# How the layer-0 attention slots are interleaved with the expert tiles in the shared step list

A Trainium2 kernel in raw Bass, reviewed for correctness before it was run.

## The reference

~~~python
import numpy as np
import jax
import jax.numpy as jnp
def _softmax(x, axis=-1):
    return jax.nn.softmax(x, axis=axis)
def _gelu(x):
    return jax.nn.gelu(x, approximate=True)
def _silu(x):
    return jax.nn.silu(x)
def _sigmoid(x):
    return jax.nn.sigmoid(x)
def _layernorm(x, axis=-1, eps=1e-05):
    m = jnp.mean(x, axis=axis, keepdims=True)
    v = jnp.var(x, axis=axis, keepdims=True)
    return (x - m) / jnp.sqrt(v + eps)
def _scatter_add(tgt, idx, src, axis=0):
    return tgt.at[idx].add(src)
def _segment_sum(src, seg, n):
    return jax.ops.segment_sum(src, seg, n)
kernel_name = 'mk_prb_d2_jaxref_r8_11617e'
def setup_inputs(seed: int=0):
    np.random.seed(seed)
    _w = jnp.asarray
    def _L0_attn_setup():
        import jax, jax.numpy as jnp
        import numpy as np
        N_HEAD = 16
        N_KV = 4
        N_EMBD = 256
        HEAD_DIM = N_EMBD // N_HEAD
        GROUP = N_HEAD // N_KV
        key = jax.random.key(seed)
        ks = jax.random.split(key, 5)
        B, S = (2, 256)
        scale = 0.02
        return {'x': jax.random.normal(ks[0], (B, S, N_EMBD), dtype=jnp.float32), 'Wq': jax.random.normal(ks[1], (N_EMBD, N_EMBD), dtype=jnp.float32) * scale, 'Wk': jax.random.normal(ks[2], (N_EMBD, N_EMBD // GROUP), dtype=jnp.float32) * scale, 'Wv': jax.random.normal(ks[3], (N_EMBD, N_EMBD // GROUP), dtype=jnp.float32) * scale, 'Wo': jax.random.normal(ks[4], (N_EMBD, N_EMBD), dtype=jnp.float32) * scale}
    _L0_attn_in = _L0_attn_setup()
    def _L0_ffn_setup():
        import jax, jax.numpy as jnp
        import numpy as np
        E, K = (16, 4)
        C, H = (256, 448)
        B, T = (2, 64)
        STD = 0.02
        key = jax.random.key(seed)
        ks = jax.random.split(key, 5)
        x = jax.random.normal(ks[0], (B, T, C), jnp.float32)
        W_up = jax.random.normal(ks[1], (E, H, C), jnp.float32) * STD
        W_gate = jax.random.normal(ks[2], (E, H, C), jnp.float32) * STD
        W_down = jax.random.normal(ks[3], (E, C, H), jnp.float32) * STD
        gate_inp = jax.random.normal(ks[4], (E, C), jnp.float32) * STD
        return {'x': x, 'W_up': W_up, 'W_gate': W_gate, 'W_down': W_down, 'gate_inp': gate_inp}
    _L0_ffn_in = _L0_ffn_setup()
    def _L1_attn_setup():
        import jax, jax.numpy as jnp
        import numpy as np
        B, T, C, H = (4, 512, 256, 16)
        Dh = C // H
        def _feature_map(x):
            return jax.nn.elu(x) + 1.0
        key = jax.random.key(seed)
        ks = jax.random.split(key, 7)
        s = 0.02
        return {'x': jax.random.normal(ks[0], (B, T, C), dtype=jnp.float32), 'cos': jax.random.uniform(ks[1], (T, Dh), dtype=jnp.float32), 'sin': jax.random.uniform(ks[2], (T, Dh), dtype=jnp.float32), 'Wq': jax.random.normal(ks[3], (C, C), dtype=jnp.float32) * s, 'Wk': jax.random.normal(ks[4], (C, C), dtype=jnp.float32) * s, 'Wv': jax.random.normal(ks[5], (C, C), dtype=jnp.float32) * s, 'Wo': jax.random.normal(ks[6], (C, C), dtype=jnp.float32) * s}
    _L1_attn_in = _L1_attn_setup()
    def _L1_ffn_setup():
        import jax, jax.numpy as jnp
        import numpy as np
        B, S, DIM = (2, 256, 256)
        INTER = 128
        E = 8
        K = 2
        N_SHARED = 1
        ROUTE_SCALE = 1.0
        key = jax.random.key(seed)
        ks = jax.random.split(key, 8)
        s_in = 1.0 / np.sqrt(DIM)
        s_hid = 1.0 / np.sqrt(INTER)
        return {'x': jax.random.normal(ks[0], (B, S, DIM), dtype=jnp.float32), 'gate_w': jax.random.normal(ks[1], (E, DIM), dtype=jnp.float32) * s_in, 'w1': jax.random.normal(ks[2], (E, INTER, DIM), dtype=jnp.float32) * s_in, 'w2': jax.random.normal(ks[3], (E, DIM, INTER), dtype=jnp.float32) * s_hid, 'w3': jax.random.normal(ks[4], (E, INTER, DIM), dtype=jnp.float32) * s_in, 'ws1': jax.random.normal(ks[5], (N_SHARED * INTER, DIM), dtype=jnp.float32) * s_in, 'ws2': jax.random.normal(ks[6], (DIM, N_SHARED * INTER), dtype=jnp.float32) * s_hid, 'ws3': jax.random.normal(ks[7], (N_SHARED * INTER, DIM), dtype=jnp.float32) * s_in}
    _L1_ffn_in = _L1_ffn_setup()
    _d = {'L0_attn_x': _L0_attn_in['x'], 'L0_attn_Wq': _L0_attn_in['Wq'], 'L0_attn_Wk': _L0_attn_in['Wk'], 'L0_attn_Wv': _L0_attn_in['Wv'], 'L0_attn_Wo': _L0_attn_in['Wo'], 'L0_ffn_W_up': _L0_ffn_in['W_up'], 'L0_ffn_W_gate': _L0_ffn_in['W_gate'], 'L0_ffn_W_down': _L0_ffn_in['W_down'], 'L0_ffn_gate_inp': _L0_ffn_in['gate_inp'], 'L1_attn_cos': _L1_attn_in['cos'], 'L1_attn_sin': _L1_attn_in['sin'], 'L1_attn_Wq': _L1_attn_in['Wq'], 'L1_attn_Wk': _L1_attn_in['Wk'], 'L1_attn_Wv': _L1_attn_in['Wv'], 'L1_attn_Wo': _L1_attn_in['Wo'], 'L1_ffn_gate_w': _L1_ffn_in['gate_w'], 'L1_ffn_w1': _L1_ffn_in['w1'], 'L1_ffn_w2': _L1_ffn_in['w2'], 'L1_ffn_w3': _L1_ffn_in['w3'], 'L1_ffn_ws1': _L1_ffn_in['ws1'], 'L1_ffn_ws2': _L1_ffn_in['ws2'], 'L1_ffn_ws3': _L1_ffn_in['ws3']}
    _x0 = _d['L0_attn_x']
    _d['L0_attn_x'] = jax.random.normal(jax.random.fold_in(jax.random.key(seed), 1), (2, 512, 256), dtype=_x0.dtype)
    del _x0
    return _d
def reference(L0_attn_x, L0_attn_Wq, L0_attn_Wk, L0_attn_Wv, L0_attn_Wo, L0_ffn_W_up, L0_ffn_W_gate, L0_ffn_W_down, L0_ffn_gate_inp, L1_attn_cos, L1_attn_sin, L1_attn_Wq, L1_attn_Wk, L1_attn_Wv, L1_attn_Wo, L1_ffn_gate_w, L1_ffn_w1, L1_ffn_w2, L1_ffn_w3, L1_ffn_ws1, L1_ffn_ws2, L1_ffn_ws3):
    def _L0_attn_ref(x, Wq, Wk, Wv, Wo):
        import jax, jax.numpy as jnp
        import numpy as np
        N_HEAD = 16
        N_KV = 4
        N_EMBD = 256
        HEAD_DIM = N_EMBD // N_HEAD
        GROUP = N_HEAD // N_KV
        B, S, _ = x.shape
        scale = HEAD_DIM ** (-0.5)
        q = (x @ Wq).reshape(B, S, N_KV, GROUP, HEAD_DIM)
        k = (x @ Wk).reshape(B, S, N_KV, HEAD_DIM)
        v = (x @ Wv).reshape(B, S, N_KV, HEAD_DIM)
        scores = jnp.einsum('bqkgd,bskd->bkgqs', q, k) * scale
        causal = jnp.triu(jnp.ones((S, S), dtype=bool), k=1)
        scores = jnp.where(causal, jnp.finfo(scores.dtype).min, scores)
        attn = jax.nn.softmax(scores, axis=-1)
        out = jnp.einsum('bkgqs,bskd->bqkgd', attn, v)
        out = out.reshape(B, S, N_EMBD)
        return out @ Wo
    def _L0_ffn_ref(x, W_up, W_gate, W_down, gate_inp):
        import jax, jax.numpy as jnp
        import numpy as np
        E, K = (16, 4)
        C, H = (256, 448)
        B, T = (2, 64)
        STD = 0.02
        b, t, c = x.shape
        xf = x.reshape(b * t, c)
        logits = xf @ gate_inp.T
        topv, topi = jax.lax.top_k(logits, K)
        w = jax.nn.softmax(topv.astype(jnp.float32), axis=-1).astype(x.dtype)
        n = xf.shape[0]
        dense_w = jnp.zeros((n, E), x.dtype).at[jnp.arange(n)[:, None], topi].set(w)
        u = jnp.einsum('nc,ehc->neh', xf, W_up)
        g = jnp.einsum('nc,ehc->neh', xf, W_gate)
        h = jax.nn.silu(g) * u
        y = jnp.einsum('neh,ech,ne->nc', h, W_down, dense_w)
        return y.reshape(b, t, c)
    def _L1_attn_ref(x, cos, sin, Wq, Wk, Wv, Wo):
        import jax, jax.numpy as jnp
        import numpy as np
        B, T, C, H = (4, 512, 256, 16)
        Dh = C // H
        def _feature_map(x):
            return jax.nn.elu(x) + 1.0
        b, t, c = x.shape
        h, dh = (H, c // H)
        def proj(W):
            y = jnp.einsum('btc,oc->bto', x, W)
            return y.reshape(b, t, h, dh).transpose(0, 2, 1, 3)
        q = _feature_map(proj(Wq))
        k = _feature_map(proj(Wk))
        v = proj(Wv)
        kv = jnp.einsum('bhtd,bhte->bhde', k, v)
        z = 1.0 / (jnp.einsum('bhtd,bhd->bht', q, k.sum(axis=2)) + 1e-06)
        out = jnp.einsum('bhtd,bhde,bht->bhte', q, kv, z)
        out = out.transpose(0, 2, 1, 3).reshape(b, t, c)
        return jnp.einsum('btc,oc->bto', out, Wo)
    def _L1_ffn_ref(x, gate_w, w1, w2, w3, ws1, ws2, ws3):
        import jax, jax.numpy as jnp
        import numpy as np
        B, S, DIM = (2, 256, 256)
        INTER = 128
        E = 8
        K = 2
        N_SHARED = 1
        ROUTE_SCALE = 1.0
        shape = x.shape
        xf = x.reshape(-1, DIM)
        scores = jax.nn.softmax(xf @ gate_w.T, axis=-1)
        weights, idx = jax.lax.top_k(scores, K)
        weights = weights * ROUTE_SCALE
        h = jnp.einsum('td,eid->eti', xf, w1)
        g = jax.nn.silu(h) * jnp.einsum('td,eid->eti', xf, w3)
        eo = jnp.einsum('eti,edi->etd', g, w2)
        comb = jnp.einsum('tke,tk->te', jax.nn.one_hot(idx, E, dtype=xf.dtype), weights)
        y = jnp.einsum('etd,te->td', eo, comb)
        z = jax.nn.silu(xf @ ws1.T) * (xf @ ws3.T) @ ws2.T
        return (y + z).reshape(shape)
    x = L0_attn_x
    xn = _layernorm(x, axis=-1)
    x = x + _L0_attn_ref(xn, L0_attn_Wq, L0_attn_Wk, L0_attn_Wv, L0_attn_Wo) + _L0_ffn_ref(xn, L0_ffn_W_up, L0_ffn_W_gate, L0_ffn_W_down, L0_ffn_gate_inp)
    xn = _layernorm(x, axis=-1)
    x = x + _L1_attn_ref(xn, L1_attn_cos, L1_attn_sin, L1_attn_Wq, L1_attn_Wk, L1_attn_Wv, L1_attn_Wo) + _L1_ffn_ref(xn, L1_ffn_gate_w, L1_ffn_w1, L1_ffn_w2, L1_ffn_w3, L1_ffn_ws1, L1_ffn_ws2, L1_ffn_ws3)
    return x
_drawn_inputs = setup_inputs
def setup_inputs(seed=0):
    import zlib
    import numpy as np
    out = dict(_drawn_inputs(seed))
    spreads = {}
    factors = {'L0_attn_Wq': 8.0,
     'L0_attn_Wk': 7.896,
     'L0_attn_Wv': 3.094,
     'L0_attn_Wo': 3.219,
     'L0_ffn_W_up': 3.334,
     'L0_ffn_W_gate': 3.113,
     'L0_ffn_W_down': 3.161,
     'L0_ffn_gate_inp': 3.601,
     'L1_attn_Wq': 8.0,
     'L1_attn_Wk': 8.0,
     'L1_attn_Wv': 8.0,
     'L1_attn_Wo': 8.0}
    for name, (base, spread) in spreads.items():
        noise = np.random.default_rng([zlib.crc32(name.encode()), seed]).standard_normal(out[name].shape)
        drawn = base * np.exp(spread * noise) if base else spread * noise
        out[name] = jnp.asarray(drawn.astype(out[name].dtype))
    for name, factor in factors.items():
        out[name] = (out[name] * factor).astype(out[name].dtype)
    return out
~~~

## The kernel before

This version passed the check below.

Parts that the change does not touch are left out, as marked.

~~~python
from contextlib import ExitStack
import concourse.bass as bass
from concourse import mybir
F32 = mybir.dt.float32
F32R = mybir.dt.float32r
BF16 = mybir.dt.bfloat16
I32 = mybir.dt.int32
U32 = mybir.dt.uint32
ALU = mybir.AluOpType
ACT = mybir.ActivationFunctionType
AX = mybir.AxisListType
P = 128
D = 256
CC = D // P
BANK = 512
NEG = -3.0e38
EPS_LN = 1e-5
XBUF = 4
YBUF = 4
EARLY = 8
class Moe:
    SHIFT = 9
    def __init__(self, tag, experts, choices, hidden, tokens, ring):
        self.tag = tag
        self.E = experts
        self.K = choices
        self.H = hidden
        self.HP = 112 if hidden % P else P
        self.HB = hidden // self.HP
        self.NT = tokens // P
        self.tiles = (tokens * choices + experts * (P - 1)) // P
        self.ring = ring
        self.reciprocal = (1 << self.SHIFT) // ring + 1
        assert all(e * self.reciprocal >> self.SHIFT == e // ring for e in range(experts))
def at_least(eng, sem, value):
    if not isinstance(value, int) or value > 0:
        eng.wait_ge(sem, value)
def run_tiles(eng, m, parts):
    n = m.tiles
    def written_out(t, first, last):
        parts(m, t, dict(count=t - first, next=t + 1 < min(n, last), half=t % 2, xbuf=(t + 1) % XBUF, ybuf=(t - 2) % YBUF, ug=t < n, hid=1 <= t <= n, row=t + 1 < n,
                         down=2 <= t <= n + 1, gathered=16 * ((t + 1 - EARLY) // XBUF + 1) if t + 1 >= EARLY else 0, stored=16 * ((t - 2) // YBUF)))
    peeled = EARLY
    assert peeled % XBUF == 0 and XBUF == YBUF == 4
    end = peeled + (n - peeled - 1) // 4 * 4
    for t in range(peeled):
        written_out(t, 0, peeled)
    with eng.Fori(peeled, end, 4) as i:
        for u in range(4):
            parts(m, i + u, dict(count=u, next=u < 3, half=u % 2, xbuf=(u + 1) % XBUF, ybuf=(u - 2) % YBUF, ug=True, hid=True, row=True, down=True,
                                 gathered=i * 4 - EARLY * 4 + 16 * ((u + 1) // XBUF + 1), stored=i * 4 + 16 * ((u - 2) // YBUF)))
    for t in range(end, n + 2):
        written_out(t, end, n)
def mixed_steps(m, groups, tps):
    rest = []
    for step in range(-2, groups + 1):
        for i in range(16):
            slot = []
            if step + 2 < groups:
                slot.append(("score", step + 2, i))
            if 0 <= step < groups:
                slot.append(("prob", step, i))
                if i % 4 == 2 and i > 4:
                    slot.append(("value", step, i // 4 - 1))
            if step >= 1:
                if i == 1:
                    slot.append(("value", step - 1, tps - 1))
                if i == 6:
                    slot.append(("out", step - 1))
            if i == 4 and 0 <= step + 1 < groups:
                slot.append(("send", step + 1))
            if i == 9 and 0 <= step + 1 < groups:
                slot.append(("fetch", step + 1))
            if i == 1 and 0 <= step + 1 < groups:
                slot.append(("neg", step + 1))
            rest.append(slot)
    items = [("rows", 0)]
    along = (2, 0, 1, 0)
    taken = 0
    for t in range(m.tiles + 1):
        for n, piece in enumerate((([("gate", t)] if t < m.tiles else []) + ([("rows", t + 1)] if t + 1 < m.tiles else []),
                                   [("up", t), ("hidden", t)] if t < m.tiles else [],
                                   [("down", t - 1)] if t else [],
                                   [("turn", t)] if t < m.tiles else [])):
            items += piece
            for slot in rest[taken:taken + along[n]]:
                items += slot
            taken += along[n]
    left = rest[taken:]
    added = 0
    for n, slot in enumerate(left):
        items += slot
        due = max(0, n - 12) * m.NT // (len(left) - 13)
        items += [("add", t) for t in range(added, due)]
        added = max(added, due)
    return items
def group_order(i):
    s, rest = divmod(i, 8)
    pair, qt = divmod(rest, 4)
    return 2 * pair + s, qt
def build(nc, a, out):
    NTOK = a["x"].shape[0]
    NT = NTOK // P
    NB = 2
    S = NTOK // NB
    TPS = S // P
    HD = 16
    KV = 4
    GRP = 4
    G = NB * KV
    SCALE = HD ** -0.5
    m0 = Moe("m0", 16, 4, 448, NTOK, 3)
    m1 = Moe("m1", 8, 2, 128, NTOK, 8)
    m0.wug_dram, m0.wd_dram = a["wug0"], a["wd0"]
    m1.wug_dram, m1.wd_dram = a["wug1"], a["wd1"]
    steps0 = mixed_steps(m0, G, TPS)
    units = [x for x in steps0 if x[0] in ("score", "neg", "out")]
    unit_of = {x: n for n, x in enumerate(units)}
    with ExitStack() as ctx:
        def sb(name, shape, dt=F32):
            return ctx.enter_context(nc.sbuf_tensor(name, shape, dt))
        def sem(name):
            return ctx.enter_context(nc.semaphore(name))
        ps = ctx.enter_context(nc.psum_tensor("ps", [P, 8, BANK], F32))
        ident = sb("ident", [P, P])
        identb = sb("identb", [P, P], BF16)
        onesb = sb("onesb", [P, P], BF16)
        before = sb("before", [P, P], BF16)
        mask_qk = sb("mask_qk", [P, P], BF16)
        mask_kq = sb("mask_kq", [P, P], BF16)
        same_head = sb("same_head", [P, P])
        tokid = sb("tokid", [P, NT])
        iota_p = sb("iota_p", [P, P])
        place = sb("place", [P, 4, NT])
        acc = sb("acc", [P, NT, D])
        xn = sb("xn", [P, NT, D])
        xT = sb("xT", [P, CC, NTOK])
        bn = sb("bn", [P, NT, 6])
        mv = sb("mv", [P, NT, 2])
        rstd = sb("rstd", [P, 4, NT])
        wqo0 = sb("wqo0", [P, 2, CC, D])
        wq0, wo0 = wqo0[:, 0], wqo0[:, 1]
        wk0, wv0 = (sb(n, [P, CC, KV * HD]) for n in ("wk0", "wv0"))
        wq1, wkv1, wo1 = (sb(n, [P, CC, w]) for n, w in (("wq1", D), ("wkv1", 2 * D), ("wo1", D)))
        qa = sb("qa", [P, 8, NTOK], F32R)
        ka = sb("ka", [P, KV, NTOK], F32R)
        vaug = sb("vaug", [P, NT, KV, 2 * HD])
        rowmax = sb("rowmax", [P, G, 16])
        pT = sb("pT", [P, 2, GRP, S])
        oT = sb("oT", [P, 2, S])
        rsum = sb("rsum", [P, 2, TPS, GRP])
        vf = sb("vf", [P, NT, CC, P + 1])
        hl = sb("hl", [P, 2, 2, S], F32R)
        sel = sb("sel", [P, 16, P], F32R)
        nmax = sel[0:16].rearrange("p (w g) n -> p w g n", w=2)
        code = oT[:].rearrange("p a n -> p (a n)")[:, 0:4 * P].rearrange("p (w n) -> p w n", w=4)
        shift = sb("shift", [P, 2, 4])
        one_at = sb("one_at", [P, 3, 4])
        xg = sb("xg", [P, XBUF, D])
        xgT = sb("xgT", [P, 2, CC, P])
        work = sb("work", [P, 3, 2, m0.H])
        th, ga, hh = work[:, 0], work[:, 1], work[:, 2]
        hT = sb("hT", [P, 2, m0.HB, P])
        ysb = vf[:].rearrange("p t c n -> p (t c n)")[:, 0:YBUF * D].rearrange("p (b c) -> p b c", b=YBUF)
        kf = pT[:, 0].rearrange("p j n -> p (j n)").rearrange("p (t c) -> p t c", t=NT)
        qf = pT[:, 1].rearrange("p j n -> p (j n)").rearrange("p (c n) -> p c n", c=CC)
        att = kf
        KVW = P + P // HD
        kvd = oT[:].rearrange("p a n -> p (a n)").rearrange("p (b c n) -> p b c n", b=NB, c=CC)
        den = sb("den", [P, NT, 2, CC, P // HD])
        emin = hT[:].rearrange("p a b n -> p (a b n)").rearrange("p (a n) -> p a n", a=2)
        m0.wug = sb("m0wug", [P, m0.ring, CC, 2, m0.H])
        wd_flat = sb("m0wd", [P, m0.ring * m0.HB * D])
        m0.wd = wd_flat[0:m0.HP].rearrange("p (r b n) -> p r b n", r=m0.ring, b=m0.HB)
        early = wd_flat[:, 0:EARLY * D].rearrange("p (t c) -> p t c", t=EARLY)
        w_flat = m0.wug[:].rearrange("p r c w n -> p (r c w n)")
        at = m1.ring * CC * 2 * m1.H
        m1.wug = w_flat[:, 0:at].rearrange("p (r c w n) -> p r c w n", r=m1.ring, c=CC, w=2)
        m1.wd = xn[:].rearrange("p (r b) n -> p r b n", b=m1.HB)
        ws_ug = w_flat[:, at:at + CC * 2 * m1.H].rearrange("p (c w n) -> p c w n", c=CC, w=2)
        at += CC * 2 * m1.H
        ws_d = w_flat[:, at:at + D]
        assert at + D <= m0.ring * CC * 2 * m0.H and m1.ring * m1.HB == NT
        shT = wqo0[:].rearrange("p w c n -> p (w c n)")
        flat = work[:].rearrange("p a b n -> p (a b n)")
        flat_end = 6 * m0.H
        sh_th, sh_ga = (flat[:, flat_end - n * BANK:flat_end - (n - 1) * BANK] for n in (2, 1))
        for m in (m0, m1):
            t = m.tag
            T = m.tiles
            m.hot_row = flat[:, 0:NT * P].bitcast(BF16).rearrange("p (w t r) -> p w t r", w=2, t=NT)
            at = NT * P
            m.hot_tile = flat[:, at:at + NT * T].rearrange("p (t a) -> p t a", t=NT)
            at += NT * T
            assert at + 2 * NT * T <= flat_end - (2 * BANK if m is m1 else 0)
            m.hot_id = flat[:, at:at + 2 * NT * T].bitcast(BF16).rearrange("p (w h t a) -> p w h t a", w=2, h=2, t=NT)
            m.gate = sb(t + "gate", [P, CC, m.E])
            m.logits = sb(t + "logits", [P, NT, m.E])
            m.best = sb(t + "best", [P, NT, 8])
            m.index = sb(t + "index", [P, NT, 8], U32)
            m.choice = sb(t + "choice", [P, NT, m.K])
            m.weight = sb(t + "weight", [P, NT, 8])
            m.wsum = sb(t + "wsum", [P, 2, NT])
            m.onehot = sb(t + "onehot", [P, m.K, NT, m.E])
            m.member = sb(t + "member", [P, NT, m.E], BF16)
            m.earlier = sb(t + "earlier", [P, NT + 1, m.E], BF16)
            m.cnt = sb(t + "cnt", [P, 4, m.E])
            m.cnti = sb(t + "cnti", [P, 2, m.E], I32)
            m.slot = sb(t + "slot", [P, NT, m.E])
            m.slotk = sb(t + "slotk", [P, m.K, NT])
            m.sloti = sb(t + "sloti", [P, m.K, NT], U32)
            m.cmp = sb(t + "cmp", [1, m.tiles, m.E])
            m.tile_e = sb(t + "tile_e", [1, m.tiles])
            m.tab = sb(t + "tab", [1, 3, m.tiles], I32)
            m.cum = sb(t + "cum", [1, m.E], I32)
            m.split = sb(t + "split", [P, 2, m.K * NT], I32)
            m.splitf = sb(t + "splitf", [P, 2, m.K * NT])
            m.taken = sb(t + "taken", [P, m.tiles], I32)
            m.ids = sb(t + "ids", [P, m.tiles], U32)
            m.dest = sb(t + "dest", [P, m.tiles], U32)
            m.spare = sb(t + "spare", [P, 3, m.tiles])
            m.x_dram = nc.dram_tensor(t + "x", [NTOK, D], F32, kind="Internal").ap()
            m.y_dram = nc.dram_tensor(t + "y", [m.K * NTOK + m.tiles * P, D], F32, kind="Internal").ap()
            m.zbuf = 5 if m is m0 else NT
            m.z = (w_flat if m is m0 else pT[:].rearrange("p a j n -> p (a j n)"))[:, 0:m.zbuf * m.K * D].rearrange(
                "p (b k c) -> p b k c", b=m.zbuf, k=m.K)
            m.w_loaded = sem(t + "w_loaded")
            m.xn_stored = sem(t + "xn_stored")
            m.hot_ready = sem(t + "hot_ready")
            m.hot_used = sem(t + "hot_used")
            m.ids_ready = sem(t + "ids_ready")
            m.lg_ps = sem(t + "lg_ps")
            m.ex_in = sem(t + "ex_in")
            m.ex_out = sem(t + "ex_out")
            m.member_ready = sem(t + "member_ready")
            m.rank_ps = sem(t + "rank_ps")
            m.slots_ready = sem(t + "slots_ready")
            m.tab_ready = sem(t + "tab_ready")
            if m is m1:
                m.early_in = [sem(f"early_in{i}") for i in range(EARLY)]
            m.gathered = [sem(t + f"gathered{i}") for i in range(XBUF)]
            m.x_ps = sem(t + "x_ps")
            m.x_sb = sem(t + "x_sb")
            m.g_ps = sem(t + "g_ps")
            m.u_ps = sem(t + "u_ps")
            m.th_sb = sem(t + "th_sb")
            m.ga_sb = sem(t + "ga_sb")
            m.h_sb = sem(t + "h_sb")
            m.h_ps = sem(t + "h_ps")
            m.hT_sb = sem(t + "hT_sb")
            m.y_ps = sem(t + "y_ps")
            m.y_sb = sem(t + "y_sb")
            m.y_out = [sem(t + f"y_out{i}") for i in range(YBUF)]
            m.back = [sem(t + f"back{i}") for i in range(NT)]
            m.added = sem(t + "added")
        x_in = [sem(f"x_in{i}") for i in range(NB)]
        w_in0, w_in1 = sem("w_in0"), sem("w_in1")
        g_in = sem("g_in")
        ws_in = sem("ws_in")
        const = sem("const")
        pool_c = sem("pool_c")
        dve_c = sem("dve_c")
        var_ready = sem("var_ready")
        std_ready = sem("std_ready")
        xn_ready = sem("xn_ready")
        xT_ps = sem("xT_ps")
        xT_act, xT_dve = sem("xT_act"), sem("xT_dve")
        q_ps, k_ps = sem("q_ps"), sem("k_ps")
        hi_ready, lo_ready = sem("hi_ready"), sem("lo_ready")
        v_ps, v_sb = sem("v_ps"), sem("v_sb")
        sel_ready = sem("sel_ready")
        sel_ps, qk_in = sem("sel_ps"), sem("qk_in")
        s_ps, s_read = sem("s_ps"), sem("s_read")
        nmax_ready = sem("nmax_ready")
        nmax_out = sem("nmax_out")
        nmax_in = sem("nmax_in")
        nmax_dram = nc.dram_tensor("nmax", [G, 2, 16, P], F32, kind="Internal").ap()
        st_ps, p_sb = sem("st_ps"), sem("p_sb")
# ... lines 279 to 295 left out
        N_CONST = 18
# ... lines 297 to 551 left out
        def _(dve):
# ... lines 553 to 592 left out
            def choose(m):
                K, E = m.K, m.E
# ... lines 595 to 626 left out
            def first_slots(m):
                K, E = m.K, m.E
# ... lines 629 to 645 left out
            def tile_experts(m):
                E = m.E
# ... lines 648 to 664 left out
            def place_ids(m, k):
                T = m.tiles
# ... lines 667 to 848 left out
        def _(pe):
# ... lines 850 to 1000 left out
            for kind, *which in steps0:
# ... lines 1002 to 1044 left out
                elif kind == "score":
# ... lines 1046 to 1049 left out
                    L = (qt + 1) * P
# ... lines 1051 to 1181 left out
_ORDER = ["x", "wq0", "wk0", "wv0", "wo0", "gate0", "wug0", "wd0", "wq1", "wkv1", "wo1", "gate1", "wug1", "wd1", "ws_ug", "ws_d"]
def kernel(**inputs):
# ... lines 1184 to 1209 left out
    args = {k: nc.dram_tensor("in_" + k, arrays[k].shape, F32, kind="ExternalInput").ap() for k in _ORDER}
    out = nc.dram_tensor("out", arrays["x"].shape, F32, kind="ExternalOutput").ap()
# ... lines 1212 to 1215 left out
~~~

## The change

`mixed_steps` builds one static list that the engines follow, weaving the layer-0 attention work (score, prob, value, out and the row-maximum traffic) between the gate, up, down and turn pieces of the expert tiles. The change spreads the attention slots evenly, one after each of the four pieces of a tile, instead of two, none, one and none. The aim is a smoother mix for TensorE, with more attention work hidden behind the expert tiles and a shorter attention tail.

~~~diff
--- before.py
+++ after.py
@@ -74,9 +74,9 @@
             if i == 1 and 0 <= step + 1 < groups:
                 slot.append(("neg", step + 1))
             rest.append(slot)
     items = [("rows", 0)]
-    along = (2, 0, 1, 0)
+    along = (1, 1, 1, 1)
     taken = 0
     for t in range(m.tiles + 1):
         for n, piece in enumerate((([("gate", t)] if t < m.tiles else []) + ([("rows", t + 1)] if t + 1 < m.tiles else []),
                                    [("up", t), ("hidden", t)] if t < m.tiles else [],
~~~

## The check

The check is the build for the chip, then a run in the instruction-level simulator with its race detector on. The run must end, and the outputs must be finite and agree with the reference within bounds. The ways it can end:

A. it passes
B. a data race: two accesses to the same memory (SBUF, PSUM or DRAM) that nothing orders, a PSUM bank conflict among them
C. a semaphore race: a wait that different increments can meet, or an increment or clear that is not ordered with a wait and can change what the wait sees
D. deadlock or hang: instructions wait on each other for ever, whether the build finds the cycle, the simulator stops, or the run times out
E. NaN or inf turns up in an output or on the way
F. wrong values: finite, but they differ from the reference by more than the check allows
G. a read of memory that was never written or still holds another tile's data, or an access out of bounds
H. the build refuses the kernel: no space, an operand or instruction that the hardware rules do not allow, or a check of the builder such as low-precision accumulation
I. the chip stops the program with an error

## The review, before the run

**Sizes.** `NTOK` is 2·512 = 1024, so `NT` = 8 and `G = NB * KV` = 8. `m0.tiles` is (1024·4 + 16·127)//128 = 6128//128 = 47, so `for t in range(m.tiles + 1)` makes 48 trips. `for step in range(-2, groups + 1)` makes 11 steps of 16 slots, so `rest` has 176 entries.

**Slots consumed.** With `along = (2, 0, 1, 0)` each trip takes 3 slots, 144 in all, and `left` keeps 32. With `(1, 1, 1, 1)` each trip takes 4, so `taken` ends at 192. Python slices past the end quietly. All 176 slots are emitted by the end of t = 43, trips 44 to 47 get empty slices, and `left = rest[192:]` is empty.

**What the tail loop also does.** `for n, slot in enumerate(left)` is the only place that emits `("add", t)`. Before, the divisor was 32 - 13 = 19, and at n = 31 `due` was 19·8//19 = 8, so adds 0 to 7 all appeared. After, the body never runs. No division by a bad number occurs and nothing asserts, but the list holds no add items at all. No statement after the loop flushes the rest.

**Consequence for `m0.added`.** By its name and arguments, an add item combines the returned expert rows of token tile t into `acc`, waits on `m.back[t]` and increments `m.added`. Those branches are in the omitted code. The visible sizing gives a strong reason for a waiter: `m.zbuf = 5 if m is m0 else NT`. Five `z` buffers serve eight token tiles, so the return gather of tile 5 must wait until an add has released buffer 0. With no add, that count stays at zero and the queue issuing the gathers stops. `m0.z` also lies in `w_flat`, which holds `m1.wug` and `ws_ug` later. Those loads need the adds finished too, most naturally through the same semaphore. Layer 1 then cannot get its expert weights or rows, and the program cannot end.

**If the wait were absent.** The layer-0 expert term would be missing from `acc` and the output would be finite but wrong. Reuse of `z` without a wait would be a race. Engines not yet blocked might run into layer 1 without the ordering that the `back` waits gave. `ysb` lies in `vf`, so layer-1 writes there could meet unfinished stores of expert rows, if no other wait covers them. A race report could then precede the hang; this is the main competing outcome.

**Checked and found safe.**
- Attention order: `rest` is built before the weave and emitted in order, so score, prob, value, out, send, fetch and neg keep their relative order. All 176 slots are present.
- `units` and `unit_of` select only score, neg and out, so their numbering is the same as before.
- Expert order: rows, gate, up, hidden, down and turn keep their relative order and counts. `run_tiles` does not use `along`.
- Cross-order: engines that walk the same `steps0` see the same new order, so the denser weave alone should not create a cycle. A DMA queue with a hard-coded order in omitted code could be an exception.
- Shapes, dtypes, PSUM allocation and SBUF overlays are unchanged, and no new operand form reaches the build.
- Numerics: no arithmetic is altered; only the missing adds matter.

**Least trust.** `left = rest[taken:]` and the loop below it: the residual accumulation is tied to there being leftover attention slots. At least 14 leftover slots are needed for the schedule to reach all adds, and there are none.

A 2%, B 11%, C 1%, D 78%, E 1%, F 4%, G 1%, H 2%, I 0%.

Forecast: D

## The result

The version deadlocked.

~~~text
DeadlockException: Deadlock detected!
simulate(): machine quiescent with 14 timeline(s) still parked — deadlock:
  core 0 I-11356: parked on DeviceAcquire { device: Engine { engine: Activation, component: WAIT_STAGE }, role: OTHER, parts: DeviceParts { mask: 65535, mode: 0 } }
  core 0 I-1829: parked on SemWait { wait: SyncWait { sync_type: semaphore, id: 197, ant_name: Some("var_ready"), wait_mode: sem_ge_imm, wait_value: Some(2), wait_reg: None }, receive_overhead_ns: 8 }
  core 0 I-1831: parked on DeviceAcquire { device: Engine { engine: Activation, component: WAIT_STAGE }, role: OTHER, parts: DeviceParts { mask: 65535, mode: 0 } }
  core 0 I-1833: parked on DeviceAcquire { device: Engine { engine: Activation, component: WAIT_STAGE }, role: OTHER, parts: DeviceParts { mask: 65535, mode: 0 } }
  core 0 I-1835: parked on DeviceAcquire { device: Engine { engine: Activation, component: WAIT_STAGE }, role: OTHER, parts: DeviceParts { mask: 65535, mode: 0 } }
  core 0 I-1837: parked on DeviceAcquire { device: Engine { engine: Activation, component: WAIT_STAGE }, role: OTHER, parts: DeviceParts { mask: 65535, mode: 0 } }
  core 0 I-1839: parked on DeviceAcquire { device: Engine { engine: Activation, component: WAIT_STAGE }, role: OTHER, parts: DeviceParts { mask: 65535, mode: 0 } }
  core 0 I-1841: parked on DeviceAcquire { device: Engine { engine: Activation, component: WAIT_STAGE }, role: OTHER, parts: DeviceParts { mask: 65535, mode: 0 } }
  core 0 I-1843: parked on DeviceAcquire { device: Engine { engine: Activation, component: WAIT_STAGE }, role: OTHER, parts: DeviceParts { mask: 65535, mode: 0 } }
  core 0 I-253: parked on SemWait { wait: SyncWait { sync_type: semaphore, id: 139, ant_name: Some("m0added"), wait_mode: sem_ge_imm, wait_value: Some(4), wait_reg: None }, receive_overhead_ns: 0 }
  core 0 I-3057: parked on SemWait { wait: SyncWait { sync_type: semaphore, id: 139, ant_name: Some("m0added"), wait_mode: sem_ge_imm, wait_value: Some(4), wait_reg: None }, receive_overhead_ns: 11 }
  core 0 I-716: parked on SemWait { wait: SyncWait { sync_type: semaphore, id: 144, ant_name: Some("m1ids_ready"), wait_mode: sem_ge_imm, wait_value: Some(1), wait_reg: None }, receive_overhead_ns: 8 }
  core 0 I-9563: parked on SemWait { wait: SyncWait { sync_type: semaphore, id: 225, ant_name: Some("wo_add"), wait_mode: sem_ge_imm, wait_value: Some(4), wait_reg: None }, receive_overhead_ns: 12 }
  The program has branches, so an instruction said to be still to come may never run.
[cut]
~~~

## The repair

A later version passed the same check. Against the failing version:

~~~diff
--- before.py
+++ after.py
@@ -53,35 +53,35 @@
         written_out(t, end, n)
 def mixed_steps(m, groups, tps):
     rest = []
     for step in range(-2, groups + 1):
         for i in range(16):
             slot = []
             if step + 2 < groups:
                 slot.append(("score", step + 2, i))
             if 0 <= step < groups:
-                slot.append(("prob", step, i))
+                slot.insert(0, ("prob", step, i))
                 if i % 4 == 2 and i > 4:
                     slot.append(("value", step, i // 4 - 1))
             if step >= 1:
                 if i == 1:
                     slot.append(("value", step - 1, tps - 1))
                 if i == 6:
                     slot.append(("out", step - 1))
             if i == 4 and 0 <= step + 1 < groups:
                 slot.append(("send", step + 1))
             if i == 9 and 0 <= step + 1 < groups:
                 slot.append(("fetch", step + 1))
             if i == 1 and 0 <= step + 1 < groups:
                 slot.append(("neg", step + 1))
             rest.append(slot)
     items = [("rows", 0)]
-    along = (1, 1, 1, 1)
+    along = (1, 1, 1, 0)
     taken = 0
     for t in range(m.tiles + 1):
         for n, piece in enumerate((([("gate", t)] if t < m.tiles else []) + ([("rows", t + 1)] if t + 1 < m.tiles else []),
                                    [("up", t), ("hidden", t)] if t < m.tiles else [],
                                    [("down", t - 1)] if t else [],
                                    [("turn", t)] if t < m.tiles else [])):
             items += piece
             for slot in rest[taken:taken + along[n]]:
                 items += slot
~~~

## Which parts matter

Each of these was run through the same check:

- only the part of the repair at lines 62 to 62 (from `slot.append(("prob", step, i))`) of the failing version: deadlocked, as before
- only the part of the repair at lines 78 to 78 (from `along = (1, 1, 1, 1)`) of the failing version: passed the check

## Why

**The fault.** `along = (1, 1, 1, 1)` uses up every attention slot during the tile loop, and the `add` items are emitted only while slots are left over.

**Arithmetic.** `m0.tiles` is (1024·4 + 16·127)//128 = 47, so `for t in range(m.tiles + 1)` makes 48 trips. `rest` holds 11 steps of 16 slots, which is 176.

- Before, `(2, 0, 1, 0)` took 3 per trip, 144 in all, and `left` held 32. At n = 31, `due` is 19·8//19 = 8, so adds 0 to 7 were all emitted.
- After, 4 per trip exhausts the 176 slots in 44 trips. The slices of the last four trips are empty and raise nothing. `taken` ends at 192, `left = rest[taken:]` is empty, and `for n, slot in enumerate(left)` never runs. No `("add", t)` enters `items`.

**From there to the message.** In code order the adds belong at the tail of the shared list, after the tile loop. The waits on `m0added` and the code that handles an add item stand in lines left out. The report shows two instructions, I-253 and I-3057, parked on `m0added` at value 4. On the reading that add items make the increments of `m0added`, the holder is not another blocked instruction in a cycle: the instructions that would raise it were never built.

The other entries fit as consequences. I-1829 waits for `var_ready` at 2, and eight instructions wait for the Activation engine's wait stage, which suggests that I-1829 occupies it. Another instruction waits for `m1ids_ready` at 1. By their names, and with the 2 read as the second layernorm, these belong to the layer-1 layernorm and routing, which need the finished residual. This is an inference; the code of these waits is left out.

**The repair.** `along = (1, 1, 1, 0)` takes 3 per trip again. `left` again has 32 slots and all eight adds return. Run alone, this line passed, so it is the whole cure. It supplies the missing work rather than silencing the check.

The other line, `slot.insert(0, ("prob", step, i))`, only moves `prob` ahead of `score` within a slot. It emits no add. Run alone, it deadlocked as before, so it has nothing to do with the fault.

**What remains fragile.** The repaired code still ties the adds to leftover slots. From 14 leftover slots on, the last `due` equals `m.NT`. With exactly 13 the divisor is zero at n = 0, and with fewer no add is emitted. Emitting `range(added, m.NT)` after the loop would remove that dependence for short or empty tails, and the 13-slot divisor would need its own guard; not run.

**Not settled.** The report is cut: 13 of 14 parked timelines are printed. The engines of I-253 and I-3057, the count `m0added` had reached, and who raises `wo_add` are not shown. No run keeps the fourth slot per trip and also emits the adds, so the denser weave by itself is not tested.

## On a chip

It would very likely hang on a chip too: a wait for a count that no instruction in the program can supply does not end. The Trainium skill's "Debugging Trainium Hangs" names unsatisfiable semaphore waits as a cause of kernel hangs; that nothing else raises `m0added` far enough is inferred from the printed list code and the repair run, since the code that raises it is left out, and no chip run is shown.

## The review in hindsight

The review was right. The deciding step was to follow `taken` past the end of the list with numbers: "`left = rest[192:]` is empty", and then to notice that the loop over `left` "is the only place that emits `("add", t)`". It also predicted `m0.added` as the semaphore that would stop the program, and the report names it.

One link was more specific than the evidence. The review argued the wait through the five `z` buffers: "the return gather of tile 5 must wait until an add has released buffer 0". The two printed waits on `m0added` ask for 4. If each add counts one, the first reuse of a buffer would need only 1. No wait for 1 on `m0added` is among the 13 printed timelines, and the missing one is unknown. So the waiter it pictured is not confirmed. The omitted lines hold the real waits, so this could not have been read off.

Its bound of at least 14 leftover slots is correct for the printed formula. It did not mention that exactly 13 would divide by zero, which this change does not reach.

## What to carry to other kernels

When a change alters how fast a schedule consumes a list, count what is left at the end and look for other work that is emitted only while that remainder lasts. A Python slice past the end is silent, so an over-consumed list can leave instructions out without a build error. After reordering a generated step list, count the items of each kind against the expected number (here eight adds), because a semaphore wait that counts on a dropped kind may have nothing to satisfy it.
